# A change to a kernel

A Trainium2 kernel in raw Bass. Each change is traced through the code before it is run; then its result is given, and at the end why.

## The inputs

The reference program's inputs, by name, type and shape:

~~~text
L0_attn_x: float32 [2, 1024, 256]
L0_attn_wq: float32 [2048, 256]
L0_attn_wk: float32 [2048, 256]
L0_attn_wv: float32 [2048, 256]
L0_attn_wo: float32 [256, 2048]
L0_attn_q_norm_w: float32 [128]
L0_attn_k_norm_w: float32 [128]
L0_attn_rope_cos: float32 [256, 64]
L0_attn_rope_sin: float32 [256, 64]
L0_ffn_gate_w: float32 [32, 256]
L0_ffn_w_gate_up: float32 [32, 256, 352]
L0_ffn_w_down: float32 [32, 176, 256]
L0_ffn_ws_gate_up: float32 [256, 704]
L0_ffn_ws_down: float32 [352, 256]
~~~

## The kernel

This version passes the check below. Parts that the changes do not touch are left out, as marked.

~~~python
import numpy as np
import concourse.bass as bass
from concourse import mybir
# ... lines 4 to 9 stand in the diff
AX = mybir.AxisListType.X
P = 128
B, T, D = 2, 1024, 256
H, DH = 16, 128
N = B * T
NT = N // P
TT = T // P
KC = D // P
CAP = 50.0
RMS_EPS, LN_EPS = 1e-6, 1e-5
E, G, TOPG, TOPK, C = 32, 8, 3, 6, 48
EG = E // G
FI = 176
FH = FI // 2
SI = 2 * FI
SFC = [(0, 128), (128, 128), (256, 96)]
ROUTE_SCALE = 16.0
SLOTS = E * C
SC = SLOTS // P
EB = 8
# ... lines 30 to 37 stand in the diff
PROJ = [0, 7]
SSQ = [6, 13]
SUMS = [14, 19]
OUTP = [15, 20]
PJ = 6
def block_kernel(nc, x, xT_d, wqkv_d, wo_d, qn, kn, cos_d, sin_d, gw_d, wgu_d, wd_d, wsgu_d, wsd_d, out):
    rq_d = nc.dram_tensor("rq_rows", (B, T), F32, kind="Internal").ap()
    x1_d = nc.dram_tensor("x1_rows", (N, D), F32, kind="Internal").ap()
    ctx = ExitStack()
    with ctx:
        def sb(name, shape, dt=F32):
            return ctx.enter_context(nc.sbuf_tensor(name, shape, dt))
# ... lines 50 to 61 stand in the diff
                at[0] = reset
            lo = at[0]
# ... lines 64 to 90 stand in the diff
        wsd = part(3 * D).rearrange("p (c n) -> p c n", c=3)
        actS = part(3 * N).rearrange("p (c n) -> p c n", c=3)
        sil = [part(512) for _ in range(2)]
        xbT = part(KC * SLOTS).rearrange("p (c s) -> p c s", c=KC)
        xg0 = at[0]
        xg = part(SC * D).rearrange("p (m d) -> p m d", m=SC)
        sh0 = at[0]
        onehot = part(NT * SLOTS // 2).bitcast(BF16).rearrange("p (i s) -> p i s", i=NT)
        ohT = [part(SLOTS, sh0).rearrange("p (m t) -> p m t", m=SC), part(SLOTS).rearrange("p (m t) -> p m t", m=SC)]
        ybuf = part(SC * D).rearrange("p (m d) -> p m d", m=SC)
        ye = part(4 * D).rearrange("p (r d) -> p r d", r=4)
# ... lines 102 to 124 left out
        NI = 3 * E + 4
        info = sb("info", [P, NT, NI], BF16)
        wrest = sb("wrest", [P, NT, E])
        iota48 = sb("iota48", [P, C])
# ... lines 129 to 135 left out
        wsl = sb("wsl", [P, SC, E])
        wslot = sb("wslot", [P, SC])
        tok = sb("tok", [P, SC])
        tokc = sb("tokc", [P, NT, SC])
        toki = sb("toki", [P, SC], I32)
        tokr = sb("tokr", [P, 2, SC])
        stats = sb("stats", [P, NT, 6])
        mv = sb("mv", [P, NT, 2])
        lnv = sb("lnv", [P, NT])
        lnr = sb("lnr", [P, NT])
        ps = ctx.enter_context(nc.psum_tensor("ps", [P, 8, 512], F32))
# ... lines 147 to 157 stand in the diff
        rot_done, rot_free = sem("rot_done"), sem("rot_free")
        logit_done, logit_read = sem("logit_done"), sem("logit_read")
        diff_done, e_done, sel_done = sem("diff_done"), sem("e_done"), sem("sel_done")
        pos_done, onehot_done = sem("pos_done"), sem("onehot_done")
        gu_done, sil_done, act_done = sem("gu_done"), sem("sil_done"), sem("act_done")
        tok_done = sem("tok_done")
        xg_in = [sem(f"xg_in{q}") for q in range(3)]
        ew_in = [sem(f"ew_in{k}") for k in range(EB)]
        egu_done, esil_done, eact_done = sem("egu_done"), sem("esil_done"), sem("eact_done")
        ey_done, ey_evac = sem("ey_done"), sem("ey_evac")
        yb_in = [sem(f"yb_in{k}") for k in range(4)]
        oht_done, comb_done, comb_free = sem("oht_done"), sem("comb_done"), sem("comb_free")
        yw_done, var2, rln2, norm_done, out_done = sem("yw_done"), sem("var2"), sem("rln2"), sem("norm_done"), sem("out_done")
# ... lines 171 to 174 left out
        wgu_v = wgu_d.rearrange("e (c p) f -> e p c f", p=P)
        wd_v = wd_d.rearrange("e (c p) n -> e p c n", p=FH)
        def expert_pieces(k):
            lo, hi = k * C, (k + 1) * C
            out_, r = [], lo
            while r < hi:
                n = min(hi, (r // P + 1) * P) - r
                out_.append((r - lo, r % P, r // P, n))
                r += n
# ... lines 184 to 214 stand in the diff
                sp.dma_start(wsd[0:fn, c, :], wsd_d[f0:f0 + fn, :]).then_inc(moe_in, 16)
            sp.wait_ge(norm_done, 1)
            sp.dma_start(x1_v, yacc[:, :, :]).then_inc(x1_out, 16)
            with sp.Fori(0, E // EB - 1) as g:
                for k in range(EB):
                    sp.wait_ge(ey_done, g * EB + k + 1)
                    sp.dma_start(wgu[:, k], wgu_v[bass.ds(g * EB + (EB + k), 1)].rearrange("o p c f -> p (o c) f")).then_inc(ew_in[k], 16)
                    sp.dma_start(wd[:, k], wd_v[bass.ds(g * EB + (EB + k), 1)].rearrange("o p c n -> p (o c) n")).then_inc(ew_in[k], 16)
            sp.wait_ge(out_done, 16 * NT)
# ... lines 224 to 308 stand in the diff
                return ps[:, n % 2, :]
            pe.wait_ge(norm_done, 1)
            pe.wait_ge(moe_in, 16 * 5)
            for n in range(2 * KC * 2 * 2 // 2):
                i0, c = 4 * (n // KC), n % KC
                bank = rot(n)
                for s in range(4):
                    last = nc.tensor.transpose(bank[:, P * s:P * s + P], yacc[:, i0 + s, P * c:P * c + P], ident[:, :])
                last.then_inc(rot_done, 1)
            for i in range(NT):
                pe.wait_ge(rot_free, 2 * (i // 4) + 2)
                for c in range(KC):
                    last = mm(ps[:, 2, E * i:E * i + E], x1T[:, c, P * i:P * i + P], gwT[:, c, :], start=c == 0, stop=c == KC - 1)
            last.then_inc(logit_done, 1)
            def shared_up(n):
# ... lines 324 to 326 left out
                for u in range(2):
                    for k in range(KC):
                        last = mm(ps[0:fn, 4 + 2 * (n % 2) + u, :], wsgu[:, k, SI * u + f0:SI * u + f0 + fn],
# ... lines 330 to 334 left out
            for i in range(NT):
                last = mm(ps[:, 3, E * i:E * i + E], tri[:, :], sel[:, i, :], start=True, stop=i == 0)
                if i:
                    last = mm(ps[:, 3, E * i:E * i + E], onesb[:, :], selcum[:, i - 1, :], start=False, stop=True)
# ... lines 339 to 343 left out
            for q in range(3):
                bank = rot(n)
                for s in range(4):
                    m = 4 * q + s
                    for i in range(NT):
                        last = mm(bank[:, NI * s:NI * s + NI], onehot[:, i, P * m:P * m + P], info[:, i, :], start=i == 0, stop=i == NT - 1)
                last.then_inc(rot_done, 1)
                n += 1
            for q in range(3):
                pe.wait_ge(xg_in[q], 16 * 4)
                for c in range(KC):
                    bank = rot(n)
                    for s in range(4):
                        last = nc.tensor.transpose(bank[:, P * s:P * s + P], xg[:, 4 * q + s, P * c:P * c + P], ident[:, :])
# ... lines 358 to 361 left out
            with pe.Fori(0, E // EB) as g:
                def expert_down(k):
                    pe.wait_ge(eact_done, g * EB + k + 2)
                    pe.wait_ge(ey_evac, g * EB + max(k - 1, 0) + 1)
                    for u in range(2):
                        last = mm(ps[0:C, 6 + k % 2, 0:D], actE[0:FH, k % 4, u, :], wd[:, k, u, :], start=u == 0, stop=u == 1)
                    last.then_inc(ey_done, 1)
                for k in range(EB):
                    pe.wait_ge(ew_in[k], g * 32 + 32)
                    pe.wait_ge(eact_done, g * EB + max(k - 1, 0) + 1)
                    for f in range(4):
                        for c in range(KC):
                            last = mm(ps[0:FH, 4 + k % 2, C * f:C * f + C], wgu[:, k, c, FH * f:FH * f + FH],
# ... lines 375 to 380 left out
            for i in range(NT):
                if i >= 2:
                    pe.wait_ge(comb_free, i - 1)
                bank = ps[:, 2 + i % 2, 0:D]
                for c, (f0, fn) in enumerate(SFC):
                    mm(bank, actS[0:fn, c, P * i:P * i + P], wsd[0:fn, c, :], start=c == 0, stop=False)
                pe.wait_ge(oht_done, i + 1)
                for m in range(SC):
                    last = mm(bank, ohT[i % 2][:, m, :], ybuf[:, m, :], start=False, stop=m == SC - 1)
                last.then_inc(comb_done, 1)
        @block.scalar
# ... lines 392 to 422 stand in the diff
                if n >= 2:
                    act.wait_ge(act_done, n - 1)
                nc.scalar.activation(sil[n % 2][0:fn, :], ps[0:fn, 4 + 2 * (n % 2), :], ACT.Silu).then_inc(sil_done, 1)
            for n in range(4):
                shared_silu(n)
            act.wait_ge(diff_done, 1)
            nc.scalar.activation(wts[:, :, :], wts[:, :, :], ACT.Exp).then_inc(e_done, 1)
            for n in range(4, SHARED_UNITS):
                shared_silu(n)
            with act.Fori(0, E // EB) as g:
# ... lines 433 to 444 left out
                act.wait_ge(norm_done, 2 + i)
                act.dma_start(out_v[:, i, :], yacc[:, i, :]).then_inc(out_done, 16)
        @block.gpsimd
        def _(pool):
            nc.gpsimd.memset(ones[:, :], 1.0).then_inc(consts, 1)
            nc.gpsimd.memset(mhalf[:, :], -0.5).then_inc(consts, 1)
            nc.gpsimd.memset(causal[:, :], 1.0).then_inc(consts, 1)
            pool.wait_ge(consts, 3)
            nc.gpsimd.affine_select(out=causal[:, :], in_=causal[:, :], compare_op=ALU.is_ge, fill=0.0, base=0,
# ... lines 454 to 470 stand in the diff
            nc.gpsimd.memset(emask[:, :, :], 1.0).then_inc(consts, 1)
            nc.gpsimd.iota(iota48[:, :], pattern=[[1, C]], base=0, channel_multiplier=0,
                           allow_small_or_imprecise_dtypes=True).then_inc(consts, 1)
            nc.gpsimd.iota(iota128[:, :], pattern=[[1, P]], base=0, channel_multiplier=0,
                           allow_small_or_imprecise_dtypes=True).then_inc(consts, 1)
            nc.gpsimd.iota(info[:, :, 3 * E:3 * E + 1], pattern=[[0, NT], [0, 1]], base=0, channel_multiplier=1,
                           allow_small_or_imprecise_dtypes=True).then_inc(consts, 1)
            nc.gpsimd.iota(info[:, :, 3 * E + 1:3 * E + 2], pattern=[[1, NT], [0, 1]], base=0, channel_multiplier=0,
                           allow_small_or_imprecise_dtypes=True).then_inc(consts, 1)
            nc.gpsimd.memset(info[:, :, 3 * E + 2:3 * E + 4], 1.0).then_inc(consts, 1)
            pool.wait_ge(consts, 13)
# ... lines 482 to 487 left out
            pool.wait_ge(consts, 16)
            nc.gpsimd.affine_select(out=emask[:, :, :], in_=emask[:, :, :], compare_op=ALU.is_gt, fill=0.0, base=C,
                                    pattern=[[-P, SC], [C, E]], channel_multiplier=-1).then_inc(consts, 1)
            pool.wait_ge(var1, 1)
            nc.gpsimd.tensor_tensor(lnr[:, :], lnv[:, :], mhalf[:, 0:NT], ALU.pow).then_inc(rln1, 1)
            pool.wait_ge(tok_done, 1)
            pool.wait_ge(x1_out, 16)
            for m in range(SC):
                nc.gpsimd.indirect_dma_start(xg[:, m, :], None, x1_d, bass.IndirectOffsetOnAxis(ap=toki[:, m:m + 1], axis=0)).then_inc(xg_in[m // 4], 16)
            for i in range(NT):
                pool.wait_ge(var2, i + 1)
                nc.gpsimd.tensor_tensor(lnr[:, i:i + 1], lnv[:, i:i + 1], mhalf[:, 0:1], ALU.pow).then_inc(rln2, 1)
# ... lines 500 to 507 stand in the diff
            v.tensor_tensor(nrm[:, 2, :], nrm[:, 0, :], nrm[:, 1, :], ALU.mult).then_inc(g_done, 1)
# ... lines 509 to 580 stand in the diff
            for i in range(NT):
                step(v.bn_aggr(mv[:, i, :], stats[:, i, :]))
            settle()
            v.tensor_scalar(lnv[:, :], mv[:, :, 1], LN_EPS, None, ALU.add).then_inc(var1, 1)
            dve.wait_ge(rln1, 1)
            for i in range(NT):
                ins = v.tensor_scalar(yacc[:, i, :], yacc[:, i, :], mv[:, i, 0:1], lnr[:, i:i + 1], ALU.subtract, ALU.mult)
            ins.then_inc(norm_done, 1)
# ... lines 589 to 689 left out
            for part_ in range(3):
                dst = wsl if part_ == 0 else wsl
# ... lines 692 to 738 left out
def _yb_counts():
    turn, at_ = [0] * 4, []
# ... lines 741 to 746 left out
def kernel(**inputs):
# ... lines 748 to 753 left out
    wqkv = np.stack([heads(a["L0_attn_wq"]), heads(a["L0_attn_wk"]), heads(a["L0_attn_wv"])], axis=2)
    wo = a["L0_attn_wo"].reshape(D, H, DH).transpose(1, 2, 0)
# ... lines 756 to 774 left out
~~~

## The check

Each version is built for the chip and then run in the instruction-level simulator with its race detector on. The run must end, and the outputs must be finite and agree with the reference within bounds. A version can fail by a data race, a semaphore race, a deadlock, NaN or inf, wrong values, a read of memory that it has not written, or a refusal by the build. The simulator fills memory that was never written with NaN and refuses most reads of bytes that still belong to an earlier tile. The race detector takes semaphore waits and drains, with what follows from them, as order. Queue order serves between TensorE's matmuls and transposes, except in the row-tile case below; on another engine it does not order a compute instruction's write after an earlier compute instruction's read, whatever the distance. It also counts as data races, when nothing orders them, two engines on one PSUM bank and 32-partition quadrant, reads included; two matmuls from different row tiles of one tiling mode into one bank and quadrant; and two Pool instructions in which different Q7 cores both read or both write the same 16 partitions, the cores being counted from each operand's start partition. A wait on an engine's compute instruction covers its earlier compute instructions. Most reads of SBUF or PSUM bytes last written under another tensor's name are refused, padding included.

## Change 1, to the kernel above

~~~diff
--- before.py
+++ after.py
@@ -4,6 +4,7 @@
 from concourse.alu_op_type import AluOpType as ALU
 from contextlib import ExitStack
 F32 = mybir.dt.float32
+F32R = mybir.dt.float32r
 BF16 = mybir.dt.bfloat16
 I32 = mybir.dt.int32
 ACT = mybir.ActivationFunctionType
@@ -30,8 +31,18 @@
 ECH = EB * C // P
 NEG = -3.0e38
 POS = 3.0e38
-POFF = [sum(T - P * i for i in range(j)) for j in range(TT)]
-PLEN = sum(T - P * i for i in range(TT))
+RING = 4
+LAG = 3
+PJ = 6
+PROLOGUE = ["q0", "q1", "k0", "k1", "ss", "v0", "v1"]
+FIRST = ["q0", "q1", "k0", "k1", "ss", "v0", "v1"]
+SECOND = ["sums0", "nq0", "nq1", "nk0", "nk1", "op00", "nss", "op01", "op02", "op03", "nv0", "nv1",
+          "sums1", "op10", "op11", "op12", "op13"]
+HEAD = FIRST + SECOND
+LAST = [u for u in HEAD if not u.startswith("n")]
+UNITS = len(HEAD)
+UNITS0 = len(PROLOGUE)
+UNITS_ALL = UNITS0 + (H - 1) * UNITS + len(LAST)
 SHARED_UNITS = N // 512 * len(SFC)
 SHARED_FIRST = 6
 UNITS = 24
@@ -50,12 +61,45 @@
         def sem(name):
             return ctx.enter_context(nc.semaphore(name))
         yacc = sb("yacc", [P, NT, D])
-        ones = sb("ones", [P, 1])
-        zero = sb("zero", [P, 1])
+        ones = sb("ones", [P, 2])
+        causal = sb("causal", [P, P])
+        mhalf = sb("mhalf", [P, 2 * TT])
+        att = ExitStack()
+        def asb(name, shape, dt=F32):
+            return att.enter_context(nc.sbuf_tensor(name, shape, dt))
+        def pair(name, shape):
+            return asb(name + "_hi", shape, F32R), asb(name + "_lo", shape, F32R)
+        xT = pair("xT", [P, KC, N])
+        wraw = asb("wraw", [P, 3, KC, DH])
+        wqkv = pair("wqkv", [P, 3, KC, DH])
+        woraw = asb("woraw", [P, D])
+        wo = pair("wo", [P, D])
+        praw = asb("praw", [P, RING, T])
+        prob = pair("prob", [P, RING, T])
+        pacc = asb("pacc", [P, B, T])
+        qraw = asb("qraw", [P, T])
+        qf = asb("qf", [P, T])
+        qhat = pair("qhat", [P, B, T])
+        kT = pair("kT", [P, B, T])
+        vS = pair("vS", [P, B, T])
+        rqB = asb("rqB", [P, T])
+        oT = pair("oT", [P, T])
+        qsq = asb("qsq", [P, T])
+        ksq = asb("ksq", [P, T])
+        var = asb("var", [P, B, 2 * TT])
+        rstd = asb("rstd", [P, B, 2 * TT])
+        rsum = asb("rsum", [P, B, TT])
+        ghead = asb("ghead", [P, H])
+        gcur = asb("gcur", [P, 1])
+        gtmp = asb("gtmp", [P, 4, H])
+        nrm = asb("nrm", [P, 3, 1])
+        xraw = praw[:, :, :].rearrange("p r n -> p (r n)").rearrange("p (c n) -> p c n", c=KC)
+        att.close()
+        REGION = 32100
+        region = sb("region", [P, REGION])
         wgu = sb("wgu", [P, EB, KC, 2 * FI])
         wd = sb("wd", [FH, EB, 2, D])
-        REGION = 32100
-        region = sb("region", [P, REGION])
+        zero = sb("zero", [P, 1])
         at = [0]
         def part(words, reset=None):
             if reset is not None:
@@ -64,27 +108,6 @@
             at[0] += words
             assert at[0] <= REGION, at[0]
             return region[:, lo:lo + words]
-        xT = part(KC * N, 0).rearrange("p (c n) -> p c n", c=KC)
-        wqkv = part(3 * KC * DH).rearrange("p (m c d) -> p m c d", m=3, c=KC)
-        wo = part(D)
-        probs = [part(PLEN) for _ in range(B)]
-        pacc = [part(T) for _ in range(B)]
-        qraw = [part(T) for _ in range(B)]
-        qhat = [part(T) for _ in range(B)]
-        kT = [part(T) for _ in range(B)]
-        vS = [part(T).rearrange("p (j d) -> p j d", j=TT) for _ in range(B)]
-        rqB = [part(T) for _ in range(B)]
-        oT = [part(T) for _ in range(B)]
-        qsq, ksq = part(T), part(T)
-        var = [part(2 * TT) for _ in range(B)]
-        rstd = [part(2 * TT) for _ in range(B)]
-        rsum = [part(TT) for _ in range(B)]
-        ghead = part(H)
-        gcur = part(2)[:, 0:1]
-        gtmp = part(4 * H).rearrange("p (k h) -> p k h", k=4)
-        nrm = part(4).rearrange("p (k o) -> p k o", o=1)
-        causal = sb("causal", [P, P])
-        mhalf = sb("mhalf", [P, 2 * TT])
         x1T = part(KC * N, 0).rearrange("p (c n) -> p c n", c=KC)
         gwT = part(KC * E).rearrange("p (c e) -> p c e", c=KC)
         wsgu = part(KC * 2 * SI).rearrange("p (c f) -> p c f", c=KC)
@@ -147,11 +170,18 @@
         x_in, xT_in = sem("x_in"), sem("xT_in")
         small_in, w_in, wo_in = sem("small_in"), sem("w_in"), sem("wo_in")
         consts, g_done, gcur_done = sem("consts"), sem("g_done"), sem("gcur_done")
+        xhi_done, xlo_done = sem("xhi_done"), sem("xlo_done")
+        whi_done, wlo_done = sem("whi_done"), sem("wlo_done")
+        wohi_done, wolo_done = sem("wohi_done"), sem("wolo_done")
         pj_done, pj_free = sem("pj_done"), sem("pj_free")
-        sq_done, r_done, rq_out, rqB_in = sem("sq_done"), sem("r_done"), sem("rq_out"), sem("rqB_in")
-        qhat_done, s_ready, tanh_done = sem("qhat_done"), sem("s_ready"), sem("tanh_done")
-        exp_done, mask_done, pacc_done = sem("exp_done"), sem("mask_done"), sem("pacc_done")
-        o_ready, o_evac = sem("o_ready"), sem("o_evac")
+        kvhi_done, sq_done = sem("kvhi_done"), sem("sq_done")
+        r_done, rq_out, rqB_in = sem("r_done"), sem("rq_out"), sem("rqB_in")
+        qf_done, qhi_done, qlo_done = sem("qf_done"), sem("qhi_done"), sem("qlo_done")
+        s_ready, tanh_done, exp_done = sem("s_ready"), sem("tanh_done"), sem("exp_done")
+        mask_done, phi_done, plo_done = sem("mask_done"), sem("phi_done"), sem("plo_done")
+        pacc_done, pv_done = sem("pacc_done"), sem("pv_done")
+        ohi_done, o_evac = sem("ohi_done"), sem("o_evac")
+        waited = sem("waited")
         dstep = sem("dstep")
         var1, rln1 = sem("var1"), sem("rln1")
         moe_in, x1_out = sem("moe_in"), sem("x1_out")
@@ -184,31 +214,32 @@
             return out_
         @block.sync
         def _(sp):
-            sp.dma_start(xT, xT_d.rearrange("(c p) n -> p c n", p=P)).then_inc(xT_in, 16)
-            sp.dma_start(wqkv, wqkv_d[0]).then_inc(w_in, 16)
+            sp.dma_start(wraw[:, :, :, :], wqkv_d[0]).then_inc(w_in, 16)
+            sp.dma_start(xraw, xT_d.rearrange("(c p) n -> p c n", p=P)).then_inc(xT_in, 16)
             sp.dma_start(gtmp[:, 0, :], cos_d).then_inc(small_in, 16)
             sp.dma_start(gtmp[:, 1, :], sin_d).then_inc(small_in, 16)
             sp.dma_start(nrm[:, 0, :], qn).then_inc(small_in, 16)
             sp.dma_start(nrm[:, 1, :], kn).then_inc(small_in, 16)
-            sp.dma_start(wo, wo_d[0]).then_inc(wo_in, 16)
+            sp.dma_start(woraw[:, :], wo_d[0]).then_inc(wo_in, 16)
             sp.dma_start(yacc[:, :, :], x_v).then_inc(x_in, 16)
+            def rq_broadcast(step, b):
+                sp.wait_ge(r_done, step + 1)
+                sp.dma_start(rq_d[b].rearrange("(p j) -> p j", p=P), rstd[:, b, 0:TT]).then_inc(rq_out, 16)
+                sp.wait_ge(rq_out, step * 16 + 16)
+                sp.dma_start(rqB[:, :], rq_d[b:b + 1, :].to_broadcast([P, T])).then_inc(rqB_in, 16)
+            rq_broadcast(0, 0)
+            with sp.Fori(0, H - 1) as h:
+                sp.wait_ge(wlo_done, h + 1)
+                sp.dma_start(wraw[:, :, :, :], wqkv_d[bass.ds(h + 1, 1)].rearrange("o p m c d -> p (o m) c d")).then_inc(w_in, 16)
+                sp.wait_ge(wolo_done, h + 1)
+                sp.dma_start(woraw[:, :], wo_d[bass.ds(h + 1, 1)].rearrange("o p n -> p (o n)")).then_inc(wo_in, 16)
+                rq_broadcast(h * B + 1, 1)
+                rq_broadcast(h * B + 2, 0)
+            rq_broadcast(H * B - 1, 1)
+            sp.wait_ge(pj_free, UNITS_ALL)
             for k in range(EB):
                 sp.dma_start(wgu[:, k], wgu_v[k]).then_inc(ew_in[k], 16)
                 sp.dma_start(wd[:, k], wd_v[k]).then_inc(ew_in[k], 16)
-            def rq_broadcast(h, b):
-                sp.wait_ge(r_done, h * B + b + 1)
-                sp.dma_start(rq_d[b].rearrange("(p j) -> p j", p=P), rstd[b][:, 0:TT]).then_inc(rq_out, 16)
-                sp.wait_ge(rq_out, h * (16 * B) + 16 * (b + 1))
-                sp.dma_start(rqB[b], rq_d[b:b + 1, :].to_broadcast([P, T])).then_inc(rqB_in, 16)
-            with sp.Fori(0, H - 1) as h:
-                rq_broadcast(h, 0)
-                rq_broadcast(h, 1)
-                sp.dma_start(wqkv, wqkv_d[bass.ds(h + 1, 1)].rearrange("o p m c d -> p (o m) c d")).then_inc(w_in, 16)
-                sp.wait_ge(pj_done, h * UNITS + UNITS)
-                sp.dma_start(wo, wo_d[bass.ds(h + 1, 1)].rearrange("o p n -> p (o n)")).then_inc(wo_in, 16)
-            rq_broadcast(H - 1, 0)
-            rq_broadcast(H - 1, 1)
-            sp.wait_ge(pj_free, H * UNITS + 1)
             sp.dma_start(gwT, gw_d.rearrange("(c p) e -> p c e", p=P)).then_inc(moe_in, 16)
             sp.dma_start(wsgu, wsgu_d.rearrange("(c p) f -> p c f", p=P)).then_inc(moe_in, 16)
             for c, (f0, fn) in enumerate(SFC):
@@ -224,85 +255,123 @@
         @block.tensor
         def _(pe):
             mm = nc.tensor.matmul
-            pe.wait_ge(xT_in, 16)
-            pe.wait_ge(consts, 2)
-            with pe.Fori(0, H) as h:
-                def unit(k):
-                    pe.wait_ge(pj_free, h * UNITS + max(k - 1, 0) + 1)
-                    return ps[:, PJ + k % 2, :]
-                def project(b):
-                    k = PROJ[b]
-                    for m in (0, 1):
-                        for half in range(2):
-                            bank = unit(k)
-                            t0 = b * T + 512 * half
-                            for c in range(KC):
-                                last = mm(bank, wqkv[:, m, c, :], xT[:, c, t0:t0 + 512], start=c == 0, stop=c == KC - 1)
-                            last.then_inc(pj_done, 1)
-                            k += 1
-                    for half in range(2):
-                        bank = unit(k)
-                        for j in range(4):
-                            t0 = b * T + 512 * half + P * j
-                            for c in range(KC):
-                                last = mm(bank[:, P * j:P * j + P], xT[:, c, t0:t0 + P], wqkv[:, 2, c, :],
-                                          start=c == 0, stop=c == KC - 1)
-                        last.then_inc(pj_done, 1)
-                        k += 1
-                def sums_of_squares(b):
-                    bank = unit(SSQ[b])
-                    pe.wait_ge(sq_done, h * (2 * B) + 2 * (b + 1))
-                    for j in range(TT):
-                        mm(bank[:, j:j + 1], qsq.rearrange("d (p j) -> d j p", j=TT)[:, j, :], ones[:, 0:1], start=True, stop=True)
-                    for j in range(TT):
-                        last = mm(bank[:, TT + j:TT + j + 1], ksq[:, P * j:P * j + P], ones[:, 0:1], start=True, stop=True)
-                    last.then_inc(pj_done, 1)
+            pe.sem_inc(pv_done, RING)
+            def mm3(out_, left, right, start, stop):
+                mm(out_, left[0], right[0], start=start, stop=False)
+                mm(out_, left[0], right[1], start=False, stop=False)
+                return mm(out_, left[1], right[0], start=False, stop=stop)
+            def of(pair_, *at_):
+                return tuple(t[at_] for t in pair_)
+            def unit(base, n):
+                if isinstance(base, int):
+                    if base + n >= 2:
+                        pe.wait_ge(pj_free, base + n - 1)
+                else:
+                    pe.wait_ge(pj_free, base + n - 1)
+                return ps[:, PJ + (UNITS0 * (base is not PRO) + n) % 2, :]
+            PRO = 0
+            ALL = slice(None)
+            def project(base, n, what, b):
+                bank = unit(base, n)
+                half = int(what[1])
+                if what[0] in "qk":
+                    m, t0 = "qk".index(what[0]), b * T + 512 * half
+                    for c in range(KC):
+                        last = mm3(bank, of(wqkv, ALL, m, c, ALL), of(xT, ALL, c, slice(t0, t0 + 512)), c == 0, c == KC - 1)
+                else:
+                    for j in range(4):
+                        t0 = b * T + 512 * half + P * j
+                        for c in range(KC):
+                            last = mm3(bank[:, P * j:P * j + P], of(xT, ALL, c, slice(t0, t0 + P)), of(wqkv, ALL, 2, c, ALL),
+                                       c == 0, c == KC - 1)
+                last.then_inc(pj_done, 1)
+            def sums_of_squares(base, n, step):
+                bank = unit(base, n)
+                pe.wait_ge(sq_done, step * 3 + 3)
+                for j in range(TT):
+                    mm(bank[:, j:j + 1], qsq[:, :].rearrange("d (p j) -> d j p", j=TT)[:, j, :], ones[:, 0:1], start=True, stop=True)
+                for j in range(TT):
+                    last = mm(bank[:, TT + j:TT + j + 1], ksq[:, P * j:P * j + P], ones[:, 0:1], start=True, stop=True)
+                last.then_inc(pj_done, 1)
+            pe.wait_ge(consts, 4)
+            pe.wait_ge(xlo_done, 2)
+            pe.wait_ge(wlo_done, 1)
+            for n, what in enumerate(PROLOGUE):
+                if what == "ss":
+                    sums_of_squares(PRO, n, 0)
+                else:
+                    project(PRO, n, what, 0)
+            def head(h, names):
+                base = h * UNITS + UNITS0
+                def at_(name):
+                    return names.index(name)
                 def scores(b, j):
-                    pe.wait_ge(tanh_done, h * (B * TT) + max(b * TT + j - 1, 0) + 1)
+                    t = b * TT + j
+                    pe.wait_ge(tanh_done, h * (B * TT) + max(t, 1))
                     buf = ps[:, 2 * (j % 2):2 * (j % 2) + 2, :].rearrange("p k n -> p (k n)")
                     for t0, t1 in ([(P * j, 512), (512, T)] if j < 4 else [(P * j, T)]):
-                        last = mm(buf[:, t0:t1], kT[b][:, P * j:P * j + P], qhat[b][:, t0:t1], start=True, stop=True)
+                        last = mm3(buf[:, t0:t1], of(kT, ALL, b, slice(P * j, P * j + P)), of(qhat, ALL, b, slice(t0, t1)), True, True)
                     last.then_inc(s_ready, 1)
                 def values(b, j):
                     if j == 0:
                         pe.wait_ge(o_evac, h * B + b + 1)
-                    pe.wait_ge(mask_done, h * (B * TT) + b * TT + j + 1)
+                    pe.wait_ge(plo_done, h * (B * TT) + b * TT + j + 1)
                     o = ps[:, 4:6, :].rearrange("p k n -> p (k n)")
                     for t0, t1 in ([(P * j, 512), (512, T)] if j < 4 else [(P * j, T)]):
-                        o0 = POFF[j] + t0 - P * j
-                        last = mm(o[:, t0:t1], vS[b][:, j, :], probs[b][:, o0:o0 + t1 - t0],
-                                  start=j == 0, stop=(j == 3 and t1 == 512) or j == TT - 1)
-                    if j == TT - 1:
-                        last.then_inc(o_ready, 1)
-                def finish(b):
-                    bank = unit(SUMS[b])
-                    pe.wait_ge(pacc_done, h * (B * TT) + (b + 1) * TT)
+                        last = mm3(o[:, t0:t1], of(vS, ALL, b, slice(P * j, P * j + P)), of(prob, ALL, j % RING, slice(t0 - P * j, t1 - P * j)),
+                                   j == 0, (j == 3 and t1 == 512) or j == TT - 1)
+                    last.then_inc(pv_done, 1)
+                def sums(b):
+                    bank = unit(base, at_(f"sums{b}"))
+                    pe.wait_ge(pacc_done, h * (B * TT) + (b + 1) * TT + RING)
                     for j in range(TT):
-                        last = mm(bank[:, j:j + 1], pacc[b][:, P * j:P * j + P], ones[:, 0:1], start=True, stop=True)
+                        last = mm(bank[:, j:j + 1], pacc[:, b, P * j:P * j + P], ones[:, 0:1], start=True, stop=True)
                     last.then_inc(pj_done, 1)
-                    pe.wait_ge(o_evac, h * B + b + 2)
-                    for u in range(4):
-                        bank = unit(OUTP[b] + u)
-                        for s in range(2):
-                            last = mm(bank[:, D * s:D * s + D], oT[b][:, P * (2 * u + s):P * (2 * u + s) + P], wo, start=True, stop=True)
-                        last.then_inc(pj_done, 1)
-                pe.wait_ge(w_in, h * 16 + 16)
-                project(0)
-                sums_of_squares(0)
-                project(1)
-                sums_of_squares(1)
+                def out_proj(b, u):
+                    bank = unit(base, at_(f"op{b}{u}"))
+                    if u == 0:
+                        pe.wait_ge(o_evac, h * B + b + 2)
+                        if b == 0:
+                            pe.wait_ge(wolo_done, h + 1)
+                    for s in range(2):
+                        t0 = P * (2 * u + s)
+                        last = mm3(bank[:, D * s:D * s + D], of(oT, ALL, slice(t0, t0 + P)), of(wo, ALL, ALL), True, True)
+                    last.then_inc(pj_done, 1)
+                def beside(name):
+                    if name not in names:
+                        return
+                    n, nxt = at_(name), name.startswith("n")
+                    what = name[1:] if nxt else name
+                    if what.startswith("sums"):
+                        sums(int(what[4]))
+                    elif what.startswith("op"):
+                        out_proj(int(what[2]), int(what[3]))
+                    elif what == "ss":
+                        sums_of_squares(base, n, h * B + (2 if nxt else 1))
+                    else:
+                        if name == "nq0":
+                            pe.wait_ge(wlo_done, h + 2)
+                        project(base, n, what, 0 if nxt else 1)
+                plan = [
+                    [["q0", "q1"], ["k0"], ["k1"], ["ss", "pv"], ["pv", "v0"], ["pv", "v1"], ["pv"], ["pv"], ["pv", "pv", "pv"]],
+                    [["sums0", "nq0", "nq1"], ["nk0"], ["nk1", "op00"], ["nss", "pv", "op01"], ["pv", "op02"], ["pv", "op03"],
+                     ["pv"], ["pv"], ["pv", "pv", "pv", "nv0", "nv1", "sums1", "op10", "op11", "op12", "op13"]],
+                ]
                 for b in range(B):
-                    pe.wait_ge(qhat_done, h * B + b + 2)
-                    for j in range(TT):
-                        scores(b, j)
-                        if j >= 2:
-                            values(b, j - 2)
-                        if b == 1 and j == 2:
-                            pe.wait_ge(wo_in, h * 16 + 16)
-                            finish(0)
-                    values(b, TT - 2)
-                    values(b, TT - 1)
-                finish(1)
+                    pe.wait_ge(qlo_done, h * B + b + 1)
+                    pv = 0
+                    for j in range(TT + 1):
+                        if j < TT:
+                            scores(b, j)
+                        for name in plan[b][j]:
+                            if name == "pv":
+                                values(b, pv)
+                                pv += 1
+                            else:
+                                beside(name)
+            with pe.Fori(0, H - 1) as h:
+                head(h, HEAD)
+            head(H - 1, LAST)
             def rot(n):
                 if n >= 2:
                     pe.wait_ge(rot_free, n - 1)
@@ -392,31 +461,62 @@
         def _(act):
             for first in (tanh_done, ey_evac, *yb_in):
                 act.sem_inc(first, 1)
-            with act.Fori(0, H) as h:
-                def square(b, m):
-                    act.wait_ge(pj_free, h * UNITS + PROJ[b] + 2 * (m + 1) + 1)
-                    if b == 1:
-                        act.wait_ge(pj_done, h * UNITS + SSQ[0] + 1)
-                    nc.scalar.activation((qsq, ksq)[m], (qraw, kT)[m][b], ACT.Square).then_inc(sq_done, 1)
+            def copy_hi(dst, src):
+                return nc.scalar.activation(dst, src, ACT.Copy)
+            act.wait_ge(xT_in, 16)
+            copy_hi(xT[0][:, 0, :], xraw[:, 0, :]).then_inc(xhi_done, 1)
+            copy_hi(xT[0][:, 1, :], xraw[:, 1, :]).then_inc(xhi_done, 1)
+            def square_q(base, n, step):
+                act.wait_ge(pj_free, base + n + 2)
+                nc.scalar.activation(qsq[:, :], qraw[:, :], ACT.Square).then_inc(sq_done, 1)
+            def take_k(base, n, b, half, par):
+                act.wait_ge(pj_done, base + n + 1)
+                bank = ps[:, PJ + (par + n) % 2, :]
+                nc.scalar.activation(ksq[:, 512 * half:512 * half + 512], bank, ACT.Square).then_inc(sq_done, 1)
+                copy_hi(kT[0][:, b, 512 * half:512 * half + 512], bank).then_inc(kvhi_done, 1)
+            def take_v(base, n, b, half, par):
+                act.wait_ge(pj_done, base + n + 1)
+                copy_hi(vS[0][:, b, 512 * half:512 * half + 512], ps[:, PJ + (par + n) % 2, :]).then_inc(kvhi_done, 1)
+            def projected(base, n, what, b, step, par):
+                if what == "q1":
+                    square_q(base, n - 1, step)
+                elif what[0] == "k":
+                    take_k(base, n, b, int(what[1]), par)
+                elif what[0] == "v":
+                    take_v(base, n, b, int(what[1]), par)
+            for n, what in enumerate(PROLOGUE):
+                projected(0, n, what, 0, 0, 0)
+            def head(h, names):
+                base = h * UNITS + UNITS0
                 def tanh(b, j):
-                    act.wait_ge(s_ready, h * (B * TT) + b * TT + j + 1)
+                    t = h * (B * TT) + b * TT + j
+                    act.wait_ge(s_ready, t + 1)
                     act.wait_ge(r_done, h * B + b + 1)
+                    act.wait_ge(pacc_done, t + 1)
                     buf = ps[:, 2 * (j % 2):2 * (j % 2) + 2, :].rearrange("p k n -> p (k n)")
-                    nc.scalar.activation(probs[b][:, POFF[j]:POFF[j] + T - P * j], buf[:, P * j:T], ACT.Tanh,
-                                         scale=rstd[b][:, TT + j:TT + j + 1]).then_inc(tanh_done, 1)
+                    nc.scalar.activation(praw[:, j % RING, 0:T - P * j], buf[:, P * j:T], ACT.Tanh,
+                                         scale=rstd[:, b, TT + j:TT + j + 1]).then_inc(tanh_done, 1)
                 def exp(b, j):
                     act.wait_ge(tanh_done, h * (B * TT) + b * TT + j + 2)
-                    pj = probs[b][:, POFF[j]:POFF[j] + T - P * j]
-                    nc.scalar.activation(pj, pj, ACT.Exp, scale=CAP).then_inc(exp_done, 1)
+                    tile = praw[:, j % RING, 0:T - P * j]
+                    nc.scalar.activation(tile, tile, ACT.Exp, scale=CAP).then_inc(exp_done, 1)
+                plan = ["t0 e0 q1 t1 k0 t2 e1 k1 t3 e2 t4 e3 v0 t5 e4 v1 t6 e5 t7 e6 e7 o",
+                        "t0 e0 nq1 t1 nk0 t2 e1 nk1 t3 e2 t4 e3 t5 e4 t6 e5 t7 e6 e7 o nv0 nv1"]
                 for b in range(B):
-                    square(b, 0)
-                    square(b, 1)
-                for b in range(B):
-                    for j in range(TT):
-                        tanh(b, j)
-                        if j:
-                            exp(b, j - 1)
-                    exp(b, TT - 1)
+                    for what in plan[b].split():
+                        if what[0] == "t":
+                            tanh(b, int(what[1]))
+                        elif what[0] == "e":
+                            exp(b, int(what[1]))
+                        elif what == "o":
+                            act.wait_ge(pv_done, h * (B * TT) + (b + 1) * TT + RING)
+                            copy_hi(oT[0][:, :], ps[:, 4:6, :].rearrange("p k n -> p (k n)")).then_inc(ohi_done, 1)
+                        elif what in names:
+                            nxt = what[0] == "n"
+                            projected(base, names.index(what), what[1:] if nxt else what, 0 if nxt else 1, None, UNITS0)
+            with act.Fori(0, H - 1) as h:
+                head(h, HEAD)
+            head(H - 1, LAST)
             def shared_silu(n):
                 fn = SFC[n % 3][1]
                 act.wait_ge(gu_done, n + 1)
@@ -454,17 +554,59 @@
                                     pattern=[[1, P]], channel_multiplier=-1).then_inc(consts, 1)
             pool.wait_ge(consts, 4)
             pool.wait_ge(g_done, 5)
-            with pool.Fori(0, H) as h:
-                pool.wait_ge(qhat_done, h * B + 1)
-                nc.gpsimd.tensor_copy(gcur, ghead[:, bass.ds(h, 1)]).then_inc(gcur_done, 1)
+            def hi_of(dst, src, done):
+                pool.sem_inc(waited, 1)
+                nc.gpsimd.tensor_copy(dst, src).then_inc(done, 1)
+            pool.wait_ge(w_in, 16)
+            hi_of(wqkv[0][:, :, :, :], wraw[:, :, :, :], whi_done)
+            def rms(base, n, step, b):
+                pool.wait_ge(pj_free, base + n + 1)
+                nc.gpsimd.tensor_tensor(rstd[:, b, :], var[:, b, :], mhalf[:, :], ALU.pow).then_inc(r_done, 1)
+            def queries_hi(step, b):
+                pool.wait_ge(qf_done, step + 1)
+                hi_of(qhat[0][:, b, :], qf[:, :], qhi_done)
+            nc.gpsimd.tensor_copy(gcur[:, :], ghead[:, 0:1]).then_inc(gcur_done, 1)
+            rms(0, PROLOGUE.index("ss"), 0, 0)
+            queries_hi(0, 0)
+            def head(h, names):
+                base = h * UNITS + UNITS0
+                def tile(b, j):
+                    t = h * (B * TT) + b * TT + j
+                    pool.wait_ge(exp_done, t + 1)
+                    diag = praw[:, j % RING, 0:P]
+                    nc.gpsimd.tensor_tensor(diag, diag, causal[:, :], ALU.mult).then_inc(mask_done, 1)
+                    pool.wait_ge(pv_done, t + 1)
+                    pool.wait_ge(mask_done, t + 1)
+                    hi_of(prob[0][:, j % RING, 0:T - P * j], praw[:, j % RING, 0:T - P * j], phi_done)
+                pool.wait_ge(pj_done, base)
+                pool.wait_ge(wo_in, h * 16 + 16)
+                hi_of(wo[0][:, :], woraw[:, :], wohi_done)
+                plan = ["0 1 ss 2 3 4 w q 5 g 6 7", "0 1 2 nss 3 4 nq 5 6 7"]
                 for b in range(B):
-                    pool.wait_ge(pj_free, h * UNITS + SSQ[b] + 2)
-                    nc.gpsimd.tensor_tensor(rstd[b], var[b], mhalf[:, :], ALU.pow).then_inc(r_done, 1)
-                for b in range(B):
-                    for j in range(TT):
-                        pool.wait_ge(exp_done, h * (B * TT) + b * TT + j + 1)
-                        diag = probs[b][:, POFF[j]:POFF[j] + P]
-                        nc.gpsimd.tensor_tensor(diag, diag, causal[:, :], ALU.mult).then_inc(mask_done, 1)
+                    for what in plan[b].split():
+                        if what.isdigit():
+                            tile(b, int(what))
+                        elif what == "ss":
+                            rms(base, names.index("ss"), h * B + 1, 1)
+                        elif what == "q":
+                            queries_hi(h * B + 1, 1)
+                        elif names is LAST:
+                            continue
+                        elif what == "nss":
+                            rms(base, names.index("nss"), h * B + 2, 0)
+                        elif what == "nq":
+                            queries_hi(h * B + 2, 0)
+                        elif what == "g":
+                            pool.sem_inc(waited, 1)
+                            nc.gpsimd.tensor_copy(gcur[:, :], ghead[:, bass.ds(h + 1, 1)]).then_inc(gcur_done, 1)
+                        elif what == "w":
+                            pool.wait_ge(pj_done, base + names.index("v1") + 1)
+                            pool.wait_ge(w_in, h * 16 + 32)
+                            hi_of(wqkv[0][:, :, :, :], wraw[:, :, :, :], whi_done)
+            with pool.Fori(0, H - 1) as h:
+                head(h, HEAD)
+            head(H - 1, LAST)
+            pool.wait_ge(pj_free, UNITS_ALL)
             nc.gpsimd.memset(ident[:, :], 0.0).then_inc(consts, 1)
             nc.gpsimd.memset(tri[:, :], 1.0).then_inc(consts, 1)
             nc.gpsimd.memset(onesb[:, :], 1.0).then_inc(consts, 1)
@@ -500,8 +642,11 @@
         @block.vector
         def _(dve):
             v = nc.vector
-            for first in (pj_free, o_evac, qhat_done, eact_done):
-                dve.sem_inc(first, 1)
+            dve.sem_inc(o_evac, 1)
+            dve.sem_inc(eact_done, 1)
+            dve.sem_inc(pacc_done, RING)
+            def lo_of(dst, x_, hi, done):
+                v.tensor_tensor(dst, x_, hi.bitcast(F32), ALU.subtract).then_inc(done, 1)
             dve.wait_ge(small_in, 64)
             v.tensor_tensor(gtmp[:, 2, :], gtmp[:, 0, :], gtmp[:, 0, :], ALU.mult).then_inc(g_done, 1)
             v.tensor_tensor(gtmp[:, 3, :], gtmp[:, 1, :], gtmp[:, 1, :], ALU.mult).then_inc(g_done, 1)
@@ -509,72 +654,109 @@
             dve.wait_ge(g_done, 3)
             v.tensor_tensor(gtmp[:, 2, :], gtmp[:, 2, :], gtmp[:, 3, :], ALU.add).then_inc(g_done, 1)
             dve.wait_ge(g_done, 4)
-            v.tensor_scalar(ghead, gtmp[:, 2, :], nrm[:, 2, :], DH ** -0.5 / CAP, ALU.mult, ALU.mult).then_inc(g_done, 1)
+            v.tensor_scalar(ghead[:, :], gtmp[:, 2, :], nrm[:, 2, :], DH ** -0.5 / CAP, ALU.mult, ALU.mult).then_inc(g_done, 1)
+            dve.wait_ge(whi_done, 1)
+            lo_of(wqkv[1][:, :, :, :], wraw[:, :, :, :], wqkv[0][:, :, :, :], wlo_done)
+            for c in range(KC):
+                dve.wait_ge(xhi_done, c + 1)
+                lo_of(xT[1][:, c, :], xraw[:, c, :], xT[0][:, c, :], xlo_done)
             dve.wait_ge(x_in, 16)
-            with dve.Fori(0, H) as h:
-                def unit(k):
-                    dve.wait_ge(pj_done, h * UNITS + k + 1)
-                    return ps[:, PJ + k % 2, :]
-                def projected(b):
-                    k = PROJ[b]
-                    for dst in (qraw[b], kT[b], vS[b].rearrange("p j d -> p (j d)")):
-                        for half in range(2):
-                            bank = unit(k)
-                            v.tensor_copy(dst[:, 512 * half:512 * half + 512], bank).then_inc(pj_free, 1)
-                            k += 1
-                def mean_square(b):
-                    bank = unit(SSQ[b])
-                    v.tensor_scalar(var[b], bank[:, 0:2 * TT], 1.0 / DH, RMS_EPS, ALU.mult, ALU.add).then_inc(pj_free, 1)
-                def scale_queries(b):
-                    dve.wait_ge(rqB_in, h * (16 * B) + 16 * (b + 1))
-                    dve.wait_ge(gcur_done, h + 1)
-                    v.scalar_tensor_tensor(qhat[b], qraw[b], gcur, rqB[b], ALU.mult, ALU.mult).then_inc(qhat_done, 1)
-                def add_probs(b, j):
-                    dve.wait_ge(mask_done, h * (B * TT) + b * TT + j + 1)
-                    pj = probs[b][:, POFF[j]:POFF[j] + T - P * j]
+            def projected(base, n, what, b, step, par):
+                dve.wait_ge(pj_done, base + n + 1)
+                bank = ps[:, PJ + (par + n) % 2, :]
+                if what == "ss":
+                    v.tensor_scalar(var[:, b, :], bank[:, 0:2 * TT], 1.0 / DH, RMS_EPS, ALU.mult, ALU.add).then_inc(pj_free, 1)
+                    return
+                cols = slice(512 * int(what[1]), 512 * int(what[1]) + 512)
+                if what[0] == "q":
+                    v.tensor_copy(qraw[:, cols], bank).then_inc(pj_free, 1)
+                    return
+                dve.wait_ge(kvhi_done, step * 4 + ["k0", "k1", "v0", "v1"].index(what) + 1)
+                dst = kT if what[0] == "k" else vS
+                lo_of(dst[1][:, b, cols], bank, dst[0][:, b, cols], pj_free)
+            def scale_queries(step):
+                dve.wait_ge(rqB_in, step * 16 + 16)
+                v.scalar_tensor_tensor(qf[:, :], qraw[:, :], gcur[:, :], rqB[:, :], ALU.mult, ALU.mult).then_inc(qf_done, 1)
+            def queries_lo(step, b):
+                dve.wait_ge(qhi_done, step + 1)
+                lo_of(qhat[1][:, b, :], qf[:, :], qhat[0][:, b, :], qlo_done)
+            for n, what in enumerate(PROLOGUE):
+                projected(0, n, what, 0, 0, 0)
+            dve.wait_ge(gcur_done, 1)
+            scale_queries(0)
+            queries_lo(0, 0)
+            def head(h, names):
+                base = h * UNITS + UNITS0
+                def tile(b, j):
+                    t = h * (B * TT) + b * TT + j
+                    dve.wait_ge(phi_done, t + 1)
+                    n = T - P * j
+                    raw = praw[:, j % RING, 0:n]
+                    lo_of(prob[1][:, j % RING, 0:n], raw, prob[0][:, j % RING, 0:n], plo_done)
+                    dve.wait_ge(pacc_done, t + RING)
                     if j == 0:
-                        v.tensor_copy(pacc[b], pj).then_inc(pacc_done, 1)
+                        v.tensor_copy(pacc[:, b, :], raw).then_inc(pacc_done, 1)
                     else:
-                        dve.wait_ge(pacc_done, h * (B * TT) + b * TT + j)
-                        v.tensor_tensor(pacc[b][:, P * j:T], pacc[b][:, P * j:T], pj, ALU.add).then_inc(pacc_done, 1)
-                def take_output(b):
-                    dve.wait_ge(o_ready, h * B + b + 1)
-                    v.tensor_copy(oT[b], ps[:, 4:6, :].rearrange("p k n -> p (k n)")).then_inc(o_evac, 1)
-                def finish(b):
-                    bank = unit(SUMS[b])
-                    v.reciprocal(rsum[b], bank[:, 0:TT]).then_inc(pj_free, 1)
-                    dve.wait_ge(pj_free, h * UNITS + SUMS[b] + 2)
-                    for u in range(4):
-                        bank = unit(OUTP[b] + u)
+                        v.tensor_tensor(pacc[:, b, P * j:T], pacc[:, b, P * j:T], raw, ALU.add).then_inc(pacc_done, 1)
+                def out_lo(b):
+                    dve.wait_ge(ohi_done, h * B + b + 1)
+                    lo_of(oT[1][:, :], ps[:, 4:6, :].rearrange("p k n -> p (k n)"), oT[0][:, :], o_evac)
+                def take(name):
+                    n, nxt = names.index(name), name.startswith("n")
+                    what = name[1:] if nxt else name
+                    bank = ps[:, PJ + (UNITS0 + n) % 2, :]
+                    if what.startswith("sums"):
+                        dve.wait_ge(pj_done, base + n + 1)
+                        v.reciprocal(rsum[:, int(what[4]), :], bank[:, 0:TT]).then_inc(pj_free, 1)
+                    elif what.startswith("op"):
+                        b, u = int(what[2]), int(what[3])
+                        if u == 0:
+                            dve.wait_ge(pj_free, base + names.index(f"sums{b}") + 1)
+                        dve.wait_ge(pj_done, base + n + 1)
                         for s in range(2):
                             i = 2 * u + s
                             y = yacc[:, b * TT + i, :]
-                            last = v.scalar_tensor_tensor(y, bank[:, D * s:D * s + D], rsum[b][:, i:i + 1], y, ALU.mult, ALU.add)
+                            last = v.scalar_tensor_tensor(y, bank[:, D * s:D * s + D], rsum[:, b, i:i + 1], y, ALU.mult, ALU.add)
                         last.then_inc(pj_free, 1)
-                projected(0)
-                mean_square(0)
-                projected(1)
-                scale_queries(0)
-                mean_square(1)
-                for j in range(TT):
-                    add_probs(0, j)
-                    if j == 3:
-                        scale_queries(1)
-                take_output(0)
-                add_probs(1, 0)
-                add_probs(1, 1)
-                finish(0)
-                for j in range(2, TT):
-                    add_probs(1, j)
-                take_output(1)
-                finish(1)
+                    else:
+                        projected(base, n, what, 0 if nxt else 1, h * B + (2 if nxt else 1), UNITS0)
+                plan = ["q0 q1 wo 0 k0 k1 1 ss 2 3 v0 4 v1 w q 5 ql 6 7 o",
+                        "sums0 nq0 nq1 0 nk0 nk1 1 op00 nss 2 op01 3 op02 4 op03 nq 5 nql 6 7 o nv0 nv1 sums1 op10 op11 op12 op13"]
+                for b in range(B):
+                    for what in plan[b].split():
+                        if what.isdigit():
+                            tile(b, int(what))
+                        elif what == "o":
+                            out_lo(b)
+                        elif what == "wo":
+                            dve.wait_ge(wohi_done, h + 1)
+                            lo_of(wo[1][:, :], woraw[:, :], wo[0][:, :], wolo_done)
+                        elif what == "q":
+                            scale_queries(h * B + 1)
+                        elif what == "ql":
+                            queries_lo(h * B + 1, 1)
+                        elif what in names:
+                            take(what)
+                        elif names is LAST:
+                            continue
+                        elif what == "w":
+                            dve.wait_ge(whi_done, h + 2)
+                            lo_of(wqkv[1][:, :, :, :], wraw[:, :, :, :], wqkv[0][:, :, :, :], wlo_done)
+                        elif what == "nq":
+                            dve.wait_ge(gcur_done, h + 2)
+                            scale_queries(h * B + 2)
+                        elif what == "nql":
+                            queries_lo(h * B + 2, 0)
+            with dve.Fori(0, H - 1) as h:
+                head(h, HEAD)
+            head(H - 1, LAST)
             steps = [0]
             def step(ins):
                 steps[0] += 1
                 ins.then_inc(dstep, 1)
             def settle():
                 dve.wait_ge(dstep, steps[0])
-            dve.wait_ge(pj_free, H * UNITS + 1)
+            dve.wait_ge(pj_free, UNITS_ALL)
             for i in range(NT):
                 step(v.bn_stats(stats[:, i, :], yacc[:, i, :]))
             settle()
~~~

### Trace

1. The hunks, in order.
 - Constants: `F32R`, `RING`, the lists PROLOGUE, HEAD and LAST, `UNITS0`, `UNITS_ALL`. `POFF`/`PLEN` go; the old `UNITS = 24` stays below.
 - Memory: attention buffers move from `region` to their own tensors on an `att` stack, closed before `region`, `wgu`, `wd` and `zero` are allocated. Operands become hi/lo F32R pairs; `praw`/`prob` are rings of 4.
 - Semaphores: new hi/lo ones; `qhat_done` and `o_ready` go.
 - SP: `wraw`/`woraw` loads, one `rqB`, expert loads held for `pj_free`.
 - PE: `mm3`, prologue, interleaved `head`, banks 0-3 scores, 4-5 output, 6-7 units.
 - ACT, Pool, DVE: matching plans with rounding (hi), residual (lo), evacuation.

2. Unit counting. HEAD has 7 + 17 = 24 names, so the later `UNITS = 24` agrees. LAST has 7 + 5 + 5 = 17, so `UNITS_ALL` = 7 + 15·24 + 17 = 384. The initial increment of `pj_free` is gone; does `pe.wait_ge(pj_free, base + n - 1)` still free the bank? Unit u needs unit u-2 evacuated, which is count u-1: equal. Parity: every base is 7 + 24h, odd, and all four engines use `(UNITS0 + n) % 2` outside the prologue. Closed.

3. Order of units. PE emits q0 q1 k0 k1 ss v0 v1, then sums0 nq0 nq1 nk0 nk1 op00 nss op01 op02 op03 nv0 nv1 sums1 op10..op13. The DVE plan has the same order, and LAST drops only the n names on every engine. Each half's PE plan holds eight "pv". Closed.

4. Space. Attention words: xT 8192, wraw 768, wqkv 1536, woraw 256, wo 512, praw 4096, prob 8192, pacc 2048, qraw and qf 2048, qhat/kT/vS 12288, rqB 1024, oT 2048, qsq/ksq 2048, small about 164: 45220. With yacc 4096 and 146 of constants, 49462 words or 197848 B, below about 208 KiB. The later layout grows by one word over the passing one. Closed.

5. Reused bytes. `wgu`, `wd` and the small tensors may now overlie attention buffers. SP loads them after `sp.wait_ge(pj_free, UNITS_ALL)`; Pool's `ident` memset follows the same wait, as does DVE's `bn_stats`; PE waits `norm_done` and ACT `gu_done`. Does count 384 cover the other engines? It is op13's evacuation, which follows o_evac, ACT's last copy, and the last tile's phi_done and plo_done. Yes. A read of a region part's bytes that neither it nor an earlier region part has written would now in most cases be refused rather than show old finite data; the evacuations into `xbT` are left out, so that cannot be settled. `zero` has no printed reader.

6. Scores. `tanh_done` starts at 1. Scores t waits `max(t, 1)`: t=2 waits 2, tanh 0 done, same buffer; t=8 waits 8, tanh 0..6 done. At h>0, t=0 waits 16h+1: all earlier done. The operands: kT lo precedes `queries_lo` on DVE, and `qlo_done >= h * B + b + 1` names step 2h+b. `ALL, b` indexes match. Closed.

7. The ring. `pacc_done` and `pv_done` start at 4. Tanh t waits t+1, so tile t-4 is added and hence already rounded and masked. Pool waits `pv_done, t + 1`: value product t-4 has read prob. DVE's lo write follows `phi_done`. `pacc_done, t + RING` orders each add after the previous one. `xraw` is `praw` under another view (4·1024 = 2·2048 words, same tensor); the first tanh waits `r_done` 1, which follows the prologue's evacuations and so the xlo reads. Closed.

8. Does DVE overwrite something it read without a wait, since queue order does not serve? `qf`: lo increments `qlo_done`, PE waits on it and later posts `pj_done`, which DVE awaits before the next scale. `qraw`: scale posts `qf_done`, Pool posts `qhi_done`, DVE waits in `ql`. ACT's square posts `sq_done`, which PE needs for ss, before the next q0. `rsum` has `pj_free` with PE's unit wait and `pj_done`. `var`: Pool's `r_done` reaches DVE through SP's `rqB_in`. Closed.

9. `rqB` became one buffer for both batches. DMA step s+1 waits `r_done` s+2; Pool's rms waits for the ss evacuation of step s+1, which DVE issues after scaling step s. The `rq_d` rewrite and the DMA increments are separated by the same chain, so no two transfers on `rqB_in` are in flight at once. `rstd[b]` is rewritten after Pool has waited on exps of a later half. Closed.

10. Weights. Pool's "w" waits `pj_done` for v1 (index 6, base + 7) and `w_in` 16h+32, then writes hi; DVE's lo waits `whi_done` h+2; PE's nq0 waits `wlo_done` h+2. `wo` hi waits `pj_done` at base, after op13 of the previous head; out_proj waits `wolo_done`. SP reloads only after the lo reads. `gcur` changes after Pool's "q", which waited for DVE's use. Closed.

11. PSUM sharing. ACT and DVE both read a k or v bank. `kvhi_done` sits on the last ACT read; DVE waits step·4 + index + 1, and the ACT order k0 k1 v0 v1 agrees. Banks 4-5: ACT waits `pv_done`, DVE waits `ohi_done`, PE's next j=0 waits `o_evac`. The bank rule of the Trainium skill, two engines never together on one bank and quadrant, is kept. The lo subtraction has one PSUM and one SBUF input, within its limit of one PSUM tensor input. `oT` rewriting follows a `pv_done` later on PE than the last out_proj reading it.

12. Accumulation. In `mm3` only the first product carries `start`, the other two add; separate column groups in one bank complete before the next starts, and the Trainium skill says the clear removes bits, not data. For values, j=0 starts banks 4 and 5 separately. Missing lo·lo is around 2^-24 if F32R keeps about half the mantissa; how F32R rounds is not stated in the Trainium skill. The ones-products stay F32 on both sides.

13. Deadlock? Head 0, b=0. PE: scores0, q0, q1, scores1, k0, scores2, k1, scores3, ss. ACT: t0 e0 q1 t1 k0 t2 e1 k1 t3, so all three squares arrive before t3. DVE tile 0 needs e0 only. Pool tile 4 needs pv 0, issued after ss; its exp e4 follows v0 and t5, with v0 after scores4. DVE "w q 5 ql" meets Pool "w q 5": w first, scaling, hi, then tile 5. SP has already passed wlo and wolo.
 Second half: op00 needs nk0 freed, after tile 0, whose Pool part needs pv of tile 4 in the first half: done. nss needs nk1's square after e1, fed by scores2. DVE nq follows op03 (PE j=5); Pool nq comes before its tile 5. nv0 on ACT follows "o", which needs only the three last pv. LAST skips w, g and n names everywhere. No cycle.

14. Weighing. No ordering fault, count mismatch or space overflow was found. Remaining risk: builder handling of F32R operands or nested loop expressions, and partly written region bytes in left-out lines. The riskiest new access is the prob/praw ring, closed by `pool.wait_ge(pv_done, t + 1)` and `act.wait_ge(pacc_done, t + 1)`. The forecast is a pass.

Verdict before the run: it passes the check (chance of passing: 77 in 100).

### Result

The version passed the check.

## Why change 1 passed

A near version failed with a data race:

~~~text
RaceCondition: Single-core race (core 0)
WRITE(iota48) without proper synchronization with prior op READ(rsum) which is DVE instruction #1138, but this WRITE is only synchronized with DVE instructions through #1137.
Prior Instruction I-3581 : DVE TensorScalarPtr wait:S[pj_done]>=378 out=[dt.float32@yacc_set+1024:[[4096, 128], [1, 256]]] in=[dt.float32@ps_set+3584:[[4096, 128], [1, 256]], dt.float32@rsum_set+4:[[16, 128], [1, 1]], dt.float32@yacc_set+1024:[[4096, 128], [1, 256]]] op0=AluOpType.mult reverse0=False op1=AluOpType.add reverse1=False apply_transpose=False is_tensor_scalar_addr=False is_scalar_tensor_tensor=True is_tensor_tensor_scan=False negate_second_output=False 
[cut]
~~~

From that version to this one:

~~~diff
--- before.py
+++ after.py
@@ -607,4 +607,5 @@
                 head(h, HEAD)
             head(H - 1, LAST)
+            pool.wait_ge(pj_free, UNITS_ALL)
             nc.gpsimd.memset(ident[:, :], 0.0).then_inc(consts, 1)
             nc.gpsimd.memset(tri[:, :], 1.0).then_inc(consts, 1)
~~~

The easiest place to break is the reuse of attention bytes. `att.close()` frees tensors such as `rsum`, and later `sb(...)` allocations, Pool's constants among them, take those bytes. Before the change `rsum` was cut from `region` and `iota48` was its own tensor, so Pool could fill it early. Now `pool.wait_ge(pj_free, UNITS_ALL)` holds those writes: UNITS_ALL = 7 + 15·24 + 17 = 384, op13's evacuation, DVE's last attention read.

The near version lacks only that line, and its message names the pair: the write of `iota48` against DVE's read of `rsum`. The read waits for `pj_done` 378 and takes PSUM element 3584, which is bank 7. The last head's base is 367, and op02 is index 10 of LAST, so it is op02 of batch 0.

Without the line, Pool's last waits are those of tile 7. Exp 7 follows tanh 7, whose `act.wait_ge(pacc_done, t + 1)` covers the add of tile 3. DVE's plan reads "op01 3 op02", so instruction #1137 is likely that add and #1138 the uncovered op02 read. The deciding rule comes from the check's text and the message: only waits and drains order two engines.

On a chip. No chip run of this version is shown, and a pass in the simulator leaves that open.

The trace in hindsight. The forecast was right. Step 5 decided it: it named `pj_free` at `UNITS_ALL` as what holds Pool's writes into reused bytes, and showed that count 384 covers the other engines. It did not name `rsum` or `iota48`; the message supplies that pair. Step 14 ranked the praw/prob ring as riskiest, while the near version's fault lies in the reuse.

Recounted, 24 and 17 units, 45220 words and 197848 B all stand. Two details are false, without effect on the verdict. Step 2 says that all four engines use the parity `(UNITS0 + n) % 2`, but only PE, ACT and DVE do; Pool touches no PSUM bank and only waits on the unit counts. Step 7 says that `r_done` 1 follows the prologue's evacuations, but Pool's first `rms` waits for `pj_free` 5, which covers those up to ss and not v0 and v1; the xlo reads still come before it on DVE.

Step 5's doubt about region parts in left-out lines, and step 14's about F32R operands and loop expressions, are settled for the simulator by the pass. Step 12's 2^-24 was a conditional guess; the pass shows only that the error stays within the check's bounds.

To carry over. When buffers are freed so that later tensors can take their bytes, check that each engine writing the new tensors, constants included, first waits for a count covering the last access to the old ones on every engine.
